# A change to a kernel

A Trainium2 kernel in raw Bass. Each change is traced through the code before it is run; then its result is given, and at the end why.

## The inputs

From the reference program:

~~~python
kernel_name = 'mk_xattn_ffn_d1_seqx_r4_2b2fab'
~~~

The reference program's inputs, by name, type and shape:

~~~text
x: float32 [16, 128, 256]
ctx_1024: float32 [16, 128, 256]
mask_Bx1x1xS2_ik0: int32 [16, 1, 1, 128]
mask_1x1xSxS2_ik0: int32 [1, 1, 128, 128]
L0_xattn_Wq: float32 [256, 256]
L0_xattn_bq: float32 [256]
L0_xattn_Wk: float32 [256, 256]
L0_xattn_bk: float32 [256]
L0_xattn_Wv: float32 [256, 256]
L0_xattn_bv: float32 [256]
L0_ffn_Ws1: float32 [256, 1024]
L0_ffn_bs1: float32 [1024]
L0_ffn_Ws2: float32 [512, 256]
L0_ffn_bs2: float32 [256]
L0_ffn_We1: float32 [12, 256, 1536]
L0_ffn_be1: float32 [12, 1536]
L0_ffn_We2: float32 [12, 768, 256]
L0_ffn_be2: float32 [12, 256]
L0_ffn_Wr: float32 [256, 12]
L0_ffn_br: float32 [12]
~~~

## The kernel

This version passes the check below. Parts that the changes do not touch are left out, as marked.

~~~python
import concourse.bass as bass
from concourse import mybir
P = 128
B, S, D = 16, 128, 256
H, HD = 16, 16
N = B * S
PAIRS = B // 2
E = 12
HR, HS = 3 * D, 2 * D
KC = D // P
TAU = 1.5
EPS = 1e-5
FILL = -1e30
TILES = N // P
SLOTS = (2 * N + (P - 1) * E + (E - 2)) // P
# ... lines 16 to 19 left out
VW = 2 * HD
ROWS = E + 2
BW = 2 * HR + D
SHARED_ROW, V_ROW = E, E + 1
C_ID, C_UP = 0, P
C_LOQ = 2 * P
C_LOB = C_LOQ + 1
C_ROW = C_LOB + 1
C_RANK = C_ROW + 1
C_SLOT = C_RANK + E
C_STEP = C_SLOT + SLOTS
C_ALL = C_STEP + E - 1
def build(nc, x_d, ctx_d, pad_d, sub_d, wq_d, wk_d, wv_d, bq_d, bk_d, bias_d, ws1_d, ws2_d, w1_d,
          w2_d, wr_d, br_d, const_d, out_d):
# ... lines 34 to 36 left out
    vec, act, pool, pe_ = nc.vector, nc.scalar, nc.gpsimd, nc.tensor
    xn2_dram = nc.dram_tensor("xn2_dram", (N, D), f32, kind="Internal").ap()
    rows_in = nc.dram_tensor("rows_in", (SLOTS * P, D), f32, kind="Internal").ap()
    rows_out = nc.dram_tensor("rows_out", (SLOTS * P, D), f32, kind="Internal").ap()
# ... lines 41 to 52 left out
    x_all = put("x_all", [P, TILES * D], f32)
    xn2_all = put("xn2_all", [P, TILES * D], f32)
    const = put("const", [P, C_ALL], f32)
    bias_tab = put("bias_tab", [2 * ROWS, BW], f32r)
    ident_b = put("ident_b", [P, P], bf16)
    upper_b = put("upper_b", [P, P], bf16)
    ones_b = put("ones_b", [P, P], bf16)
    sel_v = put("sel_v", [2 * ROWS, P], f32r)
    sel_s = put("sel_s", [2 * ROWS, P], f32r)
    sel_up = put("sel_up", [2 * ROWS, P], f32r)
    sel_down = put("sel_down", [2 * ROWS, P], f32r)
    wr = put("wr", [P, KC, E], f32)
    br = put("br", [P, E], f32)
    logits = put("logits", [P, TILES, E], f32)
    xrow = put("xrow", [P, D], f32)
    half = put("half", [P, 2], f32)
    eps = put("eps", [P, 2], f32)
# ... lines 70 to 81 left out
    tab_ring = put("tab_ring", [P, SLOTS], i32)
    tab_need = put("tab_need", [P, SLOTS], i32)
    tab_cum = put("tab_cum", [P, E], i32)
    sel_ind = put("sel_ind", [2 * ROWS, SLOTS], f32)
# ... lines 86 to 96 left out
    y_row = put("y_row", [P, D], f32)
    own = [at[0]]
    pad_b = put("pad_b", [P, B * S], i32, own)
    mask_b = put("mask_b", [P, B, S], bf16, own)
# ... lines 101 to 104 left out
    wqh = put("wqh", [P, KC, 512], f32r, low)
    wql = put("wql", [P, KC, 512], f32r, low)
    wkh = put("wkh", [P, KC, 512], f32r, low)
    wkl = put("wkl", [P, KC, 512], f32r, low)
    wvh = put("wvh", [P, KC, D], f32r, low)
    wvl = put("wvl", [P, KC, D], f32r, low)
# ... lines 111 to 115 left out
    v_sb = [put(f"v_sb{i}", [P, 2, H, VW], f32, low) for i in range(2)]
# ... lines 117 to 124 left out
    bqs = put("bqs", [P, 4], f32, wk1)
    bqc = put("bqc", [P, 4], f32, wk1)
    bks = put("bks", [P, 4], f32, wk1)
# ... lines 128 to 130 left out
    sub_b = put("sub_b", [P, S], i32, wk1)
    keep_s = put("keep_s", [P, S], f32, wk1)
    assert wk1[0] <= at[0]
    pro = [offset_of["stage1"]]
    wq_raw = put("wq_raw", [P, KC, 512], f32, pro)
    wk_raw = put("wk_raw", [P, KC, 512], f32, pro)
    wv_raw = put("wv_raw", [P, KC, D], f32, pro)
    pr2 = [offset_of["prob0"]]
    bias_raw = put("bias_raw", [2 * ROWS, BW], f32, pr2)
    pr3 = [offset_of["xn2_all"]]
    bias_cut = put("bias_cut", [2 * ROWS, BW], f32r, pr3)
    keep = put("keep", [P, B, S], f32, pr3)
    rt = [offset_of["pad_b"]]
# ... lines 144 to 158 left out
    past = put("past", [P, SLOTS, E - 1], f32, rt)
    past2 = put("past2", [P, SLOTS, E - 1], f32, rt)
    slot_e = put("slot_e", [P, SLOTS], f32, rt)
    slot_r = put("slot_r", [P, SLOTS], f32, rt)
# ... lines 163 to 165 left out
    ident = const[:, C_ID:C_ID + P]
# ... lines 167 to 170 left out
    step_bank = [ps_x[:, :], ps_t[:, 1, :]]
    assert len(step_bank) == 2
    def sem(name):
        return nc.alloc_semaphore(name)
    const_in, x_in, x_rest_in, ctx_in, wq_in, wk_in, wv_in = map(sem, (
        "const_in", "x_in", "x_rest_in", "ctx_in", "wq_in", "wk_in", "wv_in"))
    bias_in, mask_in, misc_in, zero_out, shared_in = map(sem, (
        "bias_in", "mask_in", "misc_in", "zero_out", "shared_in"))
    consts_ready, masks_ready, w_hi, w_ready, bias_cut_done, bias_ready = map(sem, (
        "consts_ready", "masks_ready", "w_hi", "w_ready", "bias_cut_done", "bias_ready"))
# ... lines 181 to 187 stand in the diff
    vstep, mstep, nstep, ln1_bn, pstep, pstep2, pconv = map(sem, (
        "vstep", "mstep", "nstep", "ln1_bn", "pstep", "pstep2", "pconv"))
    zero_ready = sem("zero_ready")
    chosen_ready, ranks_ready, tables_ready, rows_ready, scattered, ex_ready, gap_ready = map(sem, (
        "chosen_ready", "ranks_ready", "tables_ready", "rows_ready", "scattered", "ex_ready", "gap_ready"))
    xrow_in, xt_ready, xt_hi, xt_lo = map(sem, ("xrow_in", "xt_ready", "xt_hi", "xt_lo"))
    up_ready = [sem("up_ready0"), sem("up_ready1")]
    gelu_done = [sem("gelu_done0"), sem("gelu_done1")]
    hid_done = [sem("hid_done0"), sem("hid_done1")]
    ht_ready = [sem("ht_ready0"), sem("ht_ready1")]
    ht_hi = [sem("ht_hi0"), sem("ht_hi1")]
    ht_lo = [sem("ht_lo0"), sem("ht_lo1")]
    y_ready, y_done, y_out, sel_up_ready, sel_down_ready = map(sem, (
        "y_ready", "y_done", "y_out", "sel_up_ready", "sel_down_ready"))
    raw1_in, raw2_in, conv_hi, converted = map(sem, ("raw1_in", "raw2_in", "conv_hi", "converted"))
    gathered = [sem(f"gathered{t}") for t in range(TILES)]
    combined, stored = sem("combined"), sem("stored")
    PLAN = [["cT", "xT", "k0"], ["v", "k1"], ["r", "q0"], ["q1", "l"]]
# ... lines 206 to 216 left out
        body(0, 0, True, False)
        with eng.Fori(0, (PAIRS - 4) // 2) as i:
            body(i * 2 + 1, 1, False, False)
            body(i * 2 + 2, 0, False, False)
        body(PAIRS - 3, 1, False, False)
        body(PAIRS - 2, 0, False, False)
        body(PAIRS - 1, 1, False, True)
    UNITS = 4 * PAIRS
    PAIR_STEPS_END = 9 * (PAIRS - 1) + 5 + 2
    block = nc.Block()
# ... lines 227 to 246 stand in the diff
            sp.wait_ge(xb_ready, PROJ.index("cT") + 1)
            load_ctx(1)
            def save_xn2(q):
                sp.wait_ge(xn2_ready, q + 1)
                sp.dma_start(xn2_all[:, bass.ds(q * 2 * D, 2 * D)], xn2p[:, :, :].rearrange("p t d -> p (t d)")).then_inc(xn2_saved, 16)
                sp.dma_start(xn2_dram[bass.ds(q * 2 * P, 2 * P), :].rearrange("(t p) d -> p t d", p=P),
                             xn2p[:, :, :]).then_inc(xn2_saved, 16)
            def pair(p, par, first, last):
                if not last:
                    sp.wait_ge(xb_ready, index_of("cT", p, first, last) + 1)
# ... lines 257 to 260 left out
            with sp.Fori(0, (PAIRS - 4) // 2) as i:
# ... lines 262 to 267 left out
            def load_row(src, t, s):
                if not (isinstance(t, int) and t == 0):
                    sp.wait_ge(xt_ready, t)
                sp.dma_start(xrow[:, :], src[bass.ds(s * P, P), :]).then_inc(xrow_in, 16)
            sp.wait_ge(xn2_saved, 32 * PAIRS)
            load_row(xn2_dram, 0, 0)
            with sp.Fori(1, TILES) as s:
                load_row(xn2_dram, s, s)
            sp.wait_ge(scattered, 16 * 2 * TILES)
            def store_y(s):
                sp.wait_ge(y_done, TILES + s + 1)
                sp.dma_start(rows_out[bass.ds(s * P, P), :], y_row[:, :]).then_inc(y_out, 16)
            for s in range(3):
                load_row(rows_in, s + TILES, s)
            with sp.Fori(3, SLOTS) as s:
                store_y(s - 3)
                load_row(rows_in, s + TILES, s)
            for s in range(SLOTS - 3, SLOTS):
                store_y(s)
            for t in range(TILES):
                sp.wait_ge(combined, 2 * (t + 1))
                sp.dma_start(out_d[t * P:(t + 1) * P, :], x_all[:, t * D:(t + 1) * D]).then_inc(stored, 16)
            sp.wait_ge(stored, 16 * TILES)
        @block.tensor
        def _(pe):
            def transposes(dst, src, n):
                for c in range(KC):
                    for b in range(n):
                        last = pe_.transpose(dst[:, (c * n + b) * P:(c * n + b + 1) * P],
                                             src[:, b, c * P:(c + 1) * P], ident)
                return last
            def step(s, pp, par, idx, bank):
# ... lines 300 to 302 left out
                if s == "xT":
# ... lines 304 to 308 left out
                elif s[0] in "qk":
                    wh, wl, a = (wqh, wql, 0) if s[0] == "q" else (wkh, wkl, 1)
# ... lines 311 to 318 left out
                else:
                    for b in range(2):
                        n = 0
                        for t, w in ((aTh, wvh), (aTh, wvl), (aTl, wvh)):
# ... lines 323 to 326 left out
                        last = pe_.matmul(ps[:, b * D:(b + 1) * D], sel_v[:, :], bias_tab[:, 0:D],
                                          start=False, stop=True)
                last.then_inc(xb_ready, 1)
            def router(s, q, idx, bank):
# ... lines 331 to 335 left out
                else:
                    for b in range(2):
                        for c in range(KC):
                            last = pe_.matmul(ps[:, b * E:(b + 1) * E], xn2T[:, c, b * P:(b + 1) * P], wr[:, c, :],
                                              start=c == 0, stop=c == KC - 1)
                last.then_inc(xb_ready, 1)
            def scores(p, par, n):
# ... lines 343 to 346 left out
                for jj in range(2):
                    j = 2 * u + jj
                    pe_.matmul(ps_s[:, j, :].rearrange("p (g t) -> p g t", g=4), ident_b[:, :],
                               mask_b[:, bass.ds(p * 2 + b, 1), :].broadcast_to([P, 4, P]), start=True, stop=False)
                for jj in range(2):
                    j = 2 * u + jj
                    for g in range(4):
                        for k in (k_hi, k_lo):
                            last = pe_.matmul(ps_s[:, j, g * P:(g + 1) * P],
                                              q_st[par][32 * j:32 * j + 32, g, b * P:(b + 1) * P],
                                              k[par][32 * j:32 * j + 32, g, b * P:(b + 1) * P],
                                              start=False, stop=g == 3 and k is k_lo)
                last.then_inc(scores_ready, 1)
            def prob_transposes(U, n, jj):
# ... lines 361 to 363 left out
                for g in range(4):
                    last = pe_.transpose(ps_t[:, 0, g * P:(g + 1) * P], prob[n % 2][:, jj, g, :], ident)
                last.then_inc(pt_ready, 1)
            def values(U, n, par, batch, jj):
                b, u = n // 2, n % 2
                pe.wait_ge(pt_copied, 2 * U + jj + 1)
                if u == 0 and jj == 0 and not (isinstance(batch, int) and batch == 0):
                    pe.wait_ge(normed, batch)
                for g in range(4):
                    h = 4 * g + 2 * u + jj
                    j = 2 * u + jj
                    last = pe_.matmul(ps_o[32 * j:32 * j + VW, g * P:(g + 1) * P], v_sb[par][:, b, h, :],
                                      probT[:, jj, g, :], start=True, stop=True)
                last.then_inc(pv_done, 1)
            def out_transposes(batch):
                pe.wait_ge(ot_copied, batch + 1)
# ... lines 380 to 391 stand in the diff
                    if n == 0:
                        pe.wait_ge(xb_free, before(p, 0, 0, first, last))
                    scores(p, par, n)
                    rest = list(enumerate(steps(n, first, last)))
                    prev = not (first and n == 0)
                    pn, ppar, pbatch = (n - 1) % 4, par if n else 1 - par, p * 2 + (n - 1) // 2
                    def next_step():
                        if rest:
                            k, st = rest.pop(0)
                            idx, bank = before(p, n, k, first, last), before(par, n, k, first, last) % 2
                            if st in ("r", "l"):
                                router(st, p - 1, idx, bank)
                            else:
                                step(st, p + 1, 1 - par, idx, bank)
# ... lines 406 to 418 left out
            for jj in range(2):
                prob_transposes(UNITS - 1, 3, jj)
                values(UNITS - 1, 3, 1, B - 1, jj)
            out_transposes(B - 1)
            router("r", PAIRS - 1, PAIR_STEPS_END, PAIR_STEPS_END % 2)
            router("l", PAIRS - 1, PAIR_STEPS_END + 1, (PAIR_STEPS_END + 1) % 2)
            def up(t, s, u, routed, place):
# ... lines 426 to 434 left out
                for part in range(2):
# ... lines 436 to 443 left out
                    sel = sel_up if routed else sel_s
                    last = pe_.matmul(out, sel[:, :], bias_tab[:, lo_col:lo_col + half_w], start=False, stop=True)
# ... lines 446 to 448 left out
            def hid_transposes(t, u, routed):
# ... lines 450 to 453 left out
                for c in range(nch):
                    last = pe_.transpose(ps_t[:, u, c * P:(c + 1) * P], hid[u][:, c * P:(c + 1) * P], ident)
                last.then_inc(ht_ready[u], 1)
            def x_transposes(t):
# ... lines 458 to 460 left out
                for c in range(KC):
                    last = pe_.transpose(ps_x[:, c * P:(c + 1) * P], xrow[:, c * P:(c + 1) * P], ident)
                last.then_inc(xt_ready, 1)
            def down(t, s, routed, place):
# ... lines 465 to 480 left out
                sel = sel_down if routed else sel_s
                lo_col = 2 * HR if routed else 2 * HS
                pe_.matmul(ps_o[:, 0:D], sel[:, :], bias_tab[:, lo_col:lo_col + D], start=False, stop=True)\
                    .then_inc(y_ready, 1)
            pe.wait_ge(chosen_ready, 1)
            pe_.matmul(ps_o[:, 0:TILES * E], upper_b[:, :], chosen[:, :, :].rearrange("p t e -> p (t e)"),
                       start=True, stop=False)
            for j in range(TILES - 1):
                k = TILES - 1 - j
                pe_.matmul(ps_o[:, (j + 1) * E:TILES * E].rearrange("p (t e) -> p t e", e=E), ones_b[:, :],
                           chosen[:, j:j + 1, :].broadcast_to([P, k, E]), start=False, stop=j == TILES - 2)
            for j in range(TILES):
                last = pe_.matmul(ps_o[:, TILES * E:(TILES + 1) * E], ones_b[:, :], chosen[:, j, :],
# ... lines 494 to 528 left out
            turns = (SLOTS - 2) // TURN
# ... lines 530 to 535 left out
                    tile(s + TILES, s, True, place, prev, True)
                    prev = place
            prev = ring_place(turns * TURN)
            for s in range(turns * TURN + 1, SLOTS):
                place = ring_place(s)
                expert_ready(s)
                tile(s + TILES, s, True, place, prev, True, s == SLOTS - 1)
                prev = place
            hid_transposes(TILES + SLOTS - 1, 0, True)
            hid_transposes(TILES + SLOTS - 1, 1, True)
# ... lines 546 to 569 stand in the diff
                if s in ("xT", "cT"):
                    act.activation(aTh[s == "cT"][:, :, :], ps[:, :].rearrange("p (c n) -> p c n", c=KC),
                                   ACT.Identity).then_inc(xb_hi, 1)
                elif s[0] in "qk":
                    for gg in range(2):
                        g = 2 * int(s[1]) + gg
                        src = ps[:, gg * 256:(gg + 1) * 256]
                        if s[0] == "q":
                            last = act.activation(q_cut[:, g, :], src, ACT.Identity, bias=bqc[:, g:g + 1],
                                                  scale=const[:, C_LOQ:C_LOQ + 1])
                        else:
                            last = act.activation(k_hi[par][:, g, :], src, ACT.Identity, bias=bks[:, g:g + 1])
                    last.then_inc(xb_hi, 1)
                else:
                    sc.wait_ge(xb_free, idx)
                    act.activation(v_sb[par][:, :, :, 0:HD],
                                   ps[:, :].rearrange("p (b h d) -> p b h d", b=2, h=H), ACT.Identity)\
                        .then_inc(xb_free, 1)
            EXP_AT = 1
            def prob_copy(U, jj):
                sc.wait_ge(pt_ready, 2 * U + jj + 1)
                if not (isinstance(U, int) and U == 0):
                    sc.wait_ge(pv_done, 2 * U + jj - 1)
                act.activation(probT[:, jj, :, :], ps_t[:, 0, :].rearrange("p (g t) -> p g t", g=4),
                               ACT.Identity).then_inc(pt_copied, 1)
            def out_copy(batch):
                sc.wait_ge(pv_done, batch * 4 + 4)
                act.activation(outT[:, :], ps_o[:, :], ACT.Identity).then_inc(ot_copied, 1)
            def exp(U, n):
                sc.wait_ge(shifted, U + 1)
                act.activation(prob[n % 2][:, :, :, :], prob[n % 2][:, :, :, :], ACT.Exp, scale=1.0 / HD ** 0.5)\
                    .then_inc(exp_done, 1)
            def router(s, idx, bank):
                if s == "r":
                    ps = step_bank[bank]
                    sc.wait_ge(xb_ready, idx + 1)
                    sc.wait_ge(xb_free, idx)
# ... lines 607 to 612 stand in the diff
                    U = p * 4 + n - 1
                    rest = list(enumerate(steps(n, first, last)))
                    prev = not (first and n == 0)
                    def next_step():
                        if rest:
                            k, st = rest.pop(0)
                            idx, bank = before(p, n, k, first, last), before(par, n, k, first, last) % 2
                            if st in "rl":
                                router(st, idx, bank)
                            else:
                                step(st, p + 1, 1 - par, idx, bank)
# ... lines 624 to 636 left out
            each_pair(sc, pair)
            for jj in range(2):
                prob_copy(UNITS - 1, jj)
            out_copy(B - 1)
            router("r", PAIR_STEPS_END, PAIR_STEPS_END % 2)
            sc.wait_ge(gap_ready, 1)
            act.activation(ex[:, :], ex[:, :], ACT.Exp).then_inc(ex_ready, 1)
            def gelu(t, u, routed):
                half_w = (HR if routed else HS) // 2
                sc.wait_ge(up_ready[u], t + 1)
                if not (isinstance(t, int) and t == 0):
                    sc.wait_ge(hid_done[u], t)
                act.activation(gel[u][:, 0:half_w], ps_s[:, 2 * u + 1, 0:half_w], ACT.Gelu)\
                    .then_inc(gelu_done[u], 1)
            def hid_hi(t, u, routed):
                nch = (HR if routed else HS) // 2 // P
                sc.wait_ge(ht_ready[u], t + 1)
                if not (isinstance(t, int) and t == 0):
                    sc.wait_ge(y_ready, t)
                act.activation(hTh[u][:, 0:nch, :], ps_t[:, u, 0:nch * P].rearrange("p (c n) -> p c n", c=nch),
                               ACT.Identity).then_inc(ht_hi[u], 1)
            def x_hi(t):
                sc.wait_ge(xt_ready, t + 1)
                if not (isinstance(t, int) and t == 0):
                    sc.wait_ge(up_ready[1], t)
                act.activation(xTh[:, :, :], ps_x[:, 0:D].rearrange("p (c n) -> p c n", c=KC), ACT.Identity)\
                    .then_inc(xt_hi, 1)
            def pick_up(s):
                if not (isinstance(s, int) and s == 0):
                    sc.wait_ge(up_ready[1], s + TILES)
                act.activation(sel_up[:, :], sel_ind[:, bass.ds(s, 1)].broadcast_to([2 * ROWS, P]), ACT.Identity)\
                    .then_inc(sel_up_ready, 1)
            def pick_down(s):
                if not (isinstance(s, int) and s == 0):
                    sc.wait_ge(y_ready, s + TILES)
                act.activation(sel_down[:, :], sel_ind[:, bass.ds(s, 1)].broadcast_to([2 * ROWS, P]), ACT.Identity)\
# ... lines 673 to 688 left out
            with sc.Fori(1, TILES) as s:
                tile(s, s, False, False)
            sc.wait_ge(tables_ready, 1)
            pick_up(0)
            tile(TILES, 0, True, False)
            with sc.Fori(1, SLOTS - 1) as s:
                tile(s + TILES, s, True, True)
            tile(TILES + SLOTS - 1, SLOTS - 1, True, True, True)
            hid_hi(TILES + SLOTS - 1, 0, True)
            hid_hi(TILES + SLOTS - 1, 1, True)
            pick_down(SLOTS - 1)
        @block.vector
        def _(ve):
            own_steps = [0]
            def chain(ins):
# ... lines 704 to 733 stand in the diff
                ve.wait_ge(ln1_bn, pp * 2 + 2)
                vec.memset(tick[:, :], 0.0)
                for b in range(2):
                    last = vec.bn_aggr(mv1[:, b, :], bn1[:, b, :])
                last.then_inc(ln1_var, 1)
            def ln1_apply(pp):
                ve.wait_ge(ln1_rs, pp + 1)
                for b in range(2):
# ... lines 742 to 754 stand in the diff
                    ve.wait_ge(xb_hi, hi_idx + 1)
                if s in ("xT", "cT"):
                    a = int(s == "cT")
                    vec.tensor_tensor(aTl[a][:, :, :], ps[:, :].rearrange("p (c n) -> p c n", c=KC),
                                      aTh[a][:, :, :].bitcast(f32), ALU.subtract).then_inc(xb_free, 1)
                elif s[0] in "qk":
                    for gg in range(2):
                        g = 2 * int(s[1]) + gg
                        src = ps[:, gg * 256:(gg + 1) * 256]
                        if s[0] == "q":
                            last = vec.scalar_tensor_tensor(q_st[par][:, g, :], src, bqs[:, g:g + 1],
                                                            q_cut[:, g, :].bitcast(f32), ALU.add, ALU.subtract)
                        else:
                            last = vec.scalar_tensor_tensor(k_lo[par][:, g, :], src, bks[:, g:g + 1],
                                                            k_hi[par][:, g, :].bitcast(f32), ALU.add, ALU.subtract)
                    last.then_inc(xb_free, 1)
            def router(s, q, idx, bank):
                ps = step_bank[bank]
                if s == "l":
                    ve.wait_ge(xb_ready, idx + 1)
                    vec.tensor_tensor(logits[:, bass.ds(q * 2, 2), :], ps[:, 0:2 * E].rearrange("p (t e) -> p t e", e=E),
# ... lines 776 to 798 stand in the diff
                src = ps_s[:, 2 * u:2 * u + 2, :].rearrange("p j (g t) -> p j g t", g=4)
                if not (isinstance(U, int) and U == 0):
                    ve.wait_ge(shifted, U)
                vec.tensor_reduce(nmax[:, :, :], src, AX.X, ALU.max, negate=True).then_inc(maxed, 1)
                ve.wait_ge(maxed, U + 1)
                if not (isinstance(U, int) and U < 2):
                    ve.wait_ge(pt_ready, 2 * (U - 1))
                vec.tensor_tensor(prob[n % 2][:, :, :, :], src,
                                  nmax[:, :, :].rearrange("p j (g o) -> p j g o", o=1).broadcast_to([P, 2, 4, P]), ALU.add)\
                    .then_inc(shifted, 1)
            def norm(p, b):
                ve.wait_ge(ot_ready, p * 2 + b + 1)
                o = ps_o[:, :].rearrange("p (h d) -> p h d", d=VW)
                vec.reciprocal(rden[:, :], o[:, :, HD]).then_inc(nstep, 1)
                ve.wait_ge(nstep, (p * 2 + b) * 2 + 1)
                vec.tensor_tensor(att[:, :].rearrange("p (h d) -> p h d", d=HD), o[:, :, 0:HD],
                                  rden[:, :].rearrange("p (h o) -> p h o", o=1).broadcast_to([P, H, HD]), ALU.mult)\
                    .then_inc(normed, 1)
            def residual(p, b):
                ve.wait_ge(normed, p * 2 + b + 1)
                xs = x_all[:, bass.ds((p * 2 + b) * D, D)]
                vec.tensor_tensor(xs, xs, att[:, :], ALU.add).then_inc(added, 1)
                ve.wait_ge(added, p * 2 + b + 1)
# ... lines 822 to 829 left out
            def ln2_apply(q):
# ... lines 831 to 833 left out
                for b in range(2):
                    last = vec.tensor_scalar(xn2p[:, b, :], x_all[:, bass.ds((q * 2 + b) * D, D)], mv2[:, b, 0:1],
                                             rs2[:, b:b + 1], ALU.subtract, ALU.mult)
                last.then_inc(xn2_ready, 1)
            def pair(p, par, first, last):
                for n in range(4):
# ... lines 840 to 845 left out
                    for k, st in enumerate(steps(n, first, last)):
                        idx = before(p, n, k, first, last)
                        bank = before(par, n, k, first, last) % 2
                        if st in ("r", "l"):
                            router(st, p - 1, idx, bank)
                        else:
                            step(st, p + 1, 1 - par, idx, (p + 1) * len(HI) + (HI.index(st) if st in HI else 0), bank)
# ... lines 853 to 860 left out
                    if n == 3 and further:
                        ve.wait_ge(xb_ready, index_of("xT", p, first, last) + 1)
                        ln1_apply(p + 2)
# ... lines 864 to 870 left out
            def over_experts(a):
                return a.rearrange("p (t o) -> p t o", o=1).broadcast_to(three)
            rank = const[:, C_RANK:C_RANK + E].rearrange("p (o e) -> p o e", o=1).broadcast_to(three)
            ve.wait_ge(xb_free, PAIR_STEPS_END + 2)
            chain(vec.tensor_scalar(lg[:, :, :], logits[:, :, :], 1.0 / TAU, None, ALU.mult))
            for k, pick in ((0, pick1), (1, pick2)):
                chain(vec.tensor_reduce(top[:, k, :], lg[:, :, :], AX.X, ALU.max))
                chain(vec.tensor_tensor(eq[:, :, :], lg[:, :, :], over_experts(top[:, k, :]), ALU.is_equal))
                chain(vec.tensor_tensor(eq[:, :, :], eq[:, :, :], rank, ALU.mult))
                chain(vec.tensor_reduce(best[:, :], eq[:, :, :], AX.X, ALU.max))
                chain(vec.tensor_tensor(pick[:, :, :], rank, over_experts(best[:, :]), ALU.is_equal))
                if k == 0:
                    chain(vec.scalar_tensor_tensor(lg[:, :, :], pick[:, :, :], FILL, lg[:, :, :], ALU.mult, ALU.add))
            vec.tensor_tensor(ex[:, :], top[:, 1, :], top[:, 0, :], ALU.subtract).then_inc(gap_ready, 1)
            vec.tensor_tensor(chosen[:, :, :], pick1[:, :, :], pick2[:, :, :], ALU.add).then_inc(chosen_ready, 1)
# ... lines 886 to 888 left out
            chain(vec.tensor_scalar(cnt_i[:, :], tot, float(P - 1), None, ALU.add))
            chain(vec.tensor_scalar(cnt_s[:, :], cnt_i[:, :], 7, None, ALU.logical_shift_right))
            chain(vec.tensor_scalar(tiles_e[:, :], cnt_s[:, :], 1.0, None, ALU.max))
            chain(vec.tensor_tensor_scan(cum_e[:, :], ones_e[:, :], tiles_e[:, :], 0.0, ALU.mult, ALU.add))
            chain(vec.tensor_tensor(base_e[:, :], cum_e[:, :], tiles_e[:, :], ALU.subtract))
            chain(vec.tensor_scalar(base_e[:, :], base_e[:, :], float(P), None, ALU.mult))
            chain(vec.tensor_tensor(pos[:, :, :], ps_o[:, 0:TILES * E].rearrange("p (t e) -> p t e", e=E),
                                    base_e[:, :].rearrange("p (o e) -> p o e", o=1).broadcast_to(three), ALU.add))
            for k, pick in ((0, pick1), (1, pick2)):
                chain(vec.tensor_tensor(eq[:, :, :], pos[:, :, :], pick[:, :, :], ALU.mult))
                chain(vec.tensor_reduce(best[:, :], eq[:, :, :], AX.X, ALU.add))
# ... lines 900 to 903 left out
            wide = [P, SLOTS, E - 1]
            vec.tensor_scalar(tab_cum[:, :], cum_e[:, :], float(TILES), None, ALU.add)
            chain(vec.tensor_tensor(past[:, :, :],
                                    const[:, C_SLOT:C_SLOT + SLOTS].rearrange("p (s o) -> p s o", o=1).broadcast_to(wide),
                                    cum_e[:, 0:E - 1].rearrange("p (o e) -> p o e", o=1).broadcast_to(wide), ALU.is_ge))
            chain(vec.tensor_reduce(slot_e[:, :], past[:, :, :], AX.X, ALU.add))
            chain(vec.tensor_tensor(past2[:, :, :], past[:, :, :],
                                    const[:, C_STEP:C_STEP + E - 1].rearrange("p (o e) -> p o e", o=1).broadcast_to(wide),
                                    ALU.mult))
            chain(vec.tensor_reduce(slot_r[:, :], past2[:, :, :], AX.X, ALU.add))
            vec.tensor_copy(tab_ring[:, :], slot_r[:, :])
            vec.tensor_scalar(tab_need[:, :], slot_e[:, :], 2.0, None, ALU.add)
            vec.tensor_scalar(sel_ind[:, :], slot_e[0:2 * ROWS, :], const[0:2 * ROWS, C_ROW:C_ROW + 1], None, ALU.is_equal)\
                .then_inc(tables_ready, 1)
            ve.wait_ge(ex_ready, 1)
            chain(vec.tensor_scalar(top[:, 0, :], ex[:, :], 1.0, None, ALU.add))
            chain(vec.reciprocal(w_top[:, 0, :], top[:, 0, :]))
            chain(vec.tensor_tensor(w_top[:, 1, :], w_top[:, 0, :], ex[:, :], ALU.mult))
            def gate(t, u, routed):
# ... lines 923 to 926 left out
                vec.tensor_tensor(hid[u][:, 0:half_w], ps_s[:, 2 * u, 0:half_w], gel[u][:, 0:half_w], ALU.mult)\
                    .then_inc(hid_done[u], 1)
            def hid_lo(t, u, routed):
                nch = (HR if routed else HS) // 2 // P
                ve.wait_ge(ht_hi[u], t + 1)
                vec.tensor_tensor(hTl[u][:, 0:nch, :], ps_t[:, u, 0:nch * P].rearrange("p (c n) -> p c n", c=nch),
                                  hTh[u][:, 0:nch, :].bitcast(f32), ALU.subtract).then_inc(ht_lo[u], 1)
            def x_lo(t):
                ve.wait_ge(xt_hi, t + 1)
                vec.tensor_tensor(xTl[:, :, :], ps_x[:, 0:D].rearrange("p (c n) -> p c n", c=KC),
                                  xTh[:, :, :].bitcast(f32), ALU.subtract).then_inc(xt_lo, 1)
            def y_copy(t, s, routed):
                ve.wait_ge(y_ready, t + 1)
                if routed:
                    if not (isinstance(s, int) and s == 0):
                        ve.wait_ge(y_out, 16 * s)
                    vec.tensor_copy(y_row[:, :], ps_o[:, 0:D]).then_inc(y_done, 1)
                else:
                    a = x_all[:, bass.ds(s * D, D)]
                    vec.tensor_tensor(a, ps_o[:, 0:D], a, ALU.add).then_inc(y_done, 1)
# ... lines 947 to 962 left out
            with ve.Fori(1, SLOTS - 1) as s:
                tile(s + TILES, s, True, True)
            tile(TILES + SLOTS - 1, SLOTS - 1, True, True, True)
            hid_lo(TILES + SLOTS - 1, 0, True)
            hid_lo(TILES + SLOTS - 1, 1, True)
            y_copy(TILES + SLOTS - 1, SLOTS - 1, True)
            for t in range(TILES):
                ve.wait_ge(gathered[t], 32)
                a = x_all[:, t * D:(t + 1) * D]
                for k in range(2):
                    vec.scalar_tensor_tensor(a, gath[:, t, k, :], w_top[:, k, t:t + 1], a, ALU.mult, ALU.add)\
                        .then_inc(combined, 1)
                    ve.wait_ge(combined, 2 * t + k + 1)
        @block.gpsimd
        def _(gp):
            def rstd(var_sem, out_sem, mv, ve_t, rs_t, q, step_sem):
                gp.wait_ge(var_sem, q + 1)
                pool.tensor_tensor(ve_t[:, :], mv[:, :, 1], eps[:, :], ALU.add).then_inc(step_sem, 1)
                gp.wait_ge(step_sem, q + 1)
                pool.tensor_tensor(rs_t[:, :], ve_t[:, :], half[:, :], ALU.pow).then_inc(out_sem, 1)
            def convert(src, hi_ap, lo_ap, count):
# ... lines 984 to 990 stand in the diff
            SH = RING - 1
            convert(stage1[:, 0:W1S], ring[:, SH, 0:W1S], ring[:, SH, W1S:2 * W1S], 1)
            convert(stage2[:, 0:W2S], ring[:, SH, 2 * W1S:2 * W1S + W2S],
                    ring[:, SH, 2 * W1S + W2S:2 * W1S + 2 * W2S], 2).then_inc(converted, 1)
            def load_raw1(e):
                gp.dma_start(stage1[:, :].rearrange("p (c n) -> p c n", c=KC),
                             w1_d[e, :, :].rearrange("(c p) n -> p c n", p=P)).then_inc(raw1_in, 16)
            def load_raw2(e):
                gp.dma_start(stage2[:, :].rearrange("p (c n) -> p c n", n=D),
                             w2_d[e, :, :].rearrange("(c p) n -> p c n", p=P)).then_inc(raw2_in, 16)
            gp.wait_ge(converted, 1)
            load_raw1(0)
            load_raw2(0)
            def pair(p, par, first, last):
# ... lines 1005 to 1008 left out
            each_pair(gp, pair)
            rstd(ln2_var, ln2_rs, mv2, ve2, rs2, PAIRS - 1, pstep2)
            def expert(e):
                r = e % RING
                gp.wait_ge(raw1_in, 16 * (e + 1))
                convert(stage1[:, :], ring[:, r, 0:W1R], ring[:, r, W1R:2 * W1R], 2 * e + 3).then_inc(pconv, 1)
                gp.wait_ge(pconv, e + 1)
                if e + 1 < E:
                    load_raw1(e + 1)
                gp.wait_ge(raw2_in, 16 * (e + 1))
                convert(stage2[:, :], ring[:, r, 2 * W1R:2 * W1R + W2R], ring[:, r, 2 * W1R + W2R:], 2 * e + 4)\
                    .then_inc(converted, 1)
                gp.wait_ge(converted, e + 2)
                if e + 1 < E:
                    load_raw2(e + 1)
            gp.wait_ge(pv_done, 2 * UNITS)
            gp.wait_ge(normed, B)
            gp.wait_ge(xb_free, PAIR_STEPS_END + 2)
            expert(0)
            gp.wait_ge(rows_ready, 1)
            gp.wait_ge(zero_out, 16)
            gp.wait_ge(xn2_saved, 32 * PAIRS)
            for t in range(TILES):
                for k in range(2):
                    gp.indirect_dma_start(
                        out=rows_in, out_offset=bass.IndirectOffsetOnAxis(ap=idx_top[:, k, t:t + 1], axis=0),
                        in_=xn2_all[:, t * D:(t + 1) * D], in_offset=None).then_inc(scattered, 16)
            expert(1)
            gp.wait_ge(tables_ready, 1)
            for e in range(2, E):
                if e == 2:
                    gp.wait_ge(y_done, TILES)
                else:
                    done = gp.value_load(tab_cum[0:1, e - RING:e - RING + 1], min_val=1, max_val=SLOTS + TILES)
                    gp.wait_ge(y_done, done)
                    pool.tensor_tensor(ptick[:, :], half[:, 0:1], half[:, 0:1], ALU.add)
                expert(e)
            gp.wait_ge(y_done, TILES + SLOTS)
            gp.wait_ge(y_out, 16 * SLOTS)
            for t in range(TILES):
                for k in range(2):
                    gp.indirect_dma_start(
# ... lines 1051 to 1053 left out
def kernel(**inputs):
# ... lines 1055 to 1060 left out
    def heads(w):
        v = w.reshape(w.shape[:-1] + (4, 4, 1, HD))
        return np.ascontiguousarray(np.broadcast_to(v, w.shape[:-1] + (4, 4, 2, HD)))
# ... lines 1064 to 1068 left out
    bias = np.zeros((2, ROWS, BW), np.float32)
    bias[:, :E, :2 * HR] = arr("L0_ffn_be1")
    bias[:, :E, 2 * HR:] = arr("L0_ffn_be2")
    bias[:, SHARED_ROW, :2 * HS] = arr("L0_ffn_bs1")
    bias[:, SHARED_ROW, 2 * HS:2 * HS + D] = arr("L0_ffn_bs2")
    bias[:, V_ROW, :D] = arr("L0_xattn_bv")
    c = np.zeros((P, C_ALL), np.float32)
    c[:, C_ID:C_ID + P] = np.eye(P)
    c[:, C_UP:C_UP + P] = np.triu(np.ones((P, P)), 1)
    c[:, C_LOQ] = np.arange(P) % 32 >= HD
    c[:, C_LOB] = np.arange(P) >= ROWS
    c[:, C_ROW] = np.arange(P) % ROWS
    c[:, C_RANK:C_RANK + E] = E - np.arange(E)
    c[:, C_SLOT:C_SLOT + SLOTS] = np.arange(SLOTS)
    c[:, C_STEP:C_STEP + E - 1] = (np.arange(E - 1) + 1) % RING - np.arange(E - 1) % RING
    arrays = {
        "x": arr("x").reshape(N, D), "ctx": arr("ctx_1024").reshape(N, D),
        "pad": arr("mask_Bx1x1xS2_ik0").reshape(B * S).astype(np.int32),
        "sub": arr("mask_1x1xSxS2_ik0").reshape(S, S).astype(np.int32),
        "wq": wq, "wk": wk, "wv": wv, "bq": bq, "bk": bk, "bias": bias.reshape(2 * ROWS, BW),
        "ws1": arr("L0_ffn_Ws1"), "ws2": arr("L0_ffn_Ws2"), "w1": arr("L0_ffn_We1"), "w2": arr("L0_ffn_We2"),
        "wr": arr("L0_ffn_Wr"), "br": arr("L0_ffn_br"), "consts": c,
# ... lines 1091 to 1097 left out
    return r.results[0]["out_0"].reshape(B, S, D)
~~~

## The check

Each version is built for the chip and then run in the instruction-level simulator with its race detector on. The run must end, and the outputs must be finite and agree with the reference within bounds. A version can fail by a data race, a semaphore race, a deadlock, NaN or inf, wrong values, a read of memory that it has not written, or a refusal by the build. The simulator fills memory that was never written with NaN and refuses most reads of bytes that still belong to an earlier tile. The race detector takes semaphore waits and drains, with what follows from them, as order. Queue order serves between TensorE's matmuls and transposes, except in the row-tile case below; on another engine it does not order a compute instruction's write after an earlier compute instruction's read, whatever the distance. It also counts as data races, when nothing orders them, two engines on one PSUM bank and 32-partition quadrant, reads included; two matmuls from different row tiles of one tiling mode into one bank and quadrant; and two Pool instructions in which different Q7 cores both read or both write the same 16 partitions, the cores being counted from each operand's start partition. A wait on an engine's compute instruction covers its earlier compute instructions. Most reads of SBUF or PSUM bytes last written under another tensor's name are refused, padding included.

## Change 1, to the kernel above

~~~diff
--- before.py
+++ after.py
@@ -181,7 +181,8 @@
     scores_ready, shifted, maxed, exp_done, pt_ready, pt_copied, pv_done, normed = map(sem, (
         "scores_ready", "shifted", "maxed", "exp_done", "pt_ready", "pt_copied", "pv_done", "normed"))
     ot_copied, ot_ready = sem("ot_copied"), sem("ot_ready")
-    added = sem("added")
+    added, idents_ready, setup_ready = sem("added"), sem("idents_ready"), sem("setup_ready")
+    v_ones = sem("v_ones")
     xb_ready, xb_hi, xb_free, ln1_var, ln1_rs, ln2_var, ln2_rs, xn1_ready, xn2_ready, xn2_saved = map(sem, (
         "xb_ready", "xb_hi", "xb_free", "ln1_var", "ln1_rs", "ln2_var", "ln2_rs", "xn1_ready",
         "xn2_ready", "xn2_saved"))
@@ -227,20 +228,23 @@
     with block:
         @block.sync
         def _(sp):
-            sp.dma_start(const[:, :], const_d).then_inc(const_in, 16)
-            sp.dma_start(x_all[:, 0:4 * D].rearrange("p (t d) -> p t d", d=D),
-                         x_d[0:4 * P, :].rearrange("(t p) d -> p t d", p=P)).then_inc(x_in, 16)
+            sp.dma_start(x_all[:, 0:2 * D].rearrange("p (t d) -> p t d", d=D),
+                         x_d[0:2 * P, :].rearrange("(t p) d -> p t d", p=P)).then_inc(x_in, 16)
             sp.dma_start(cbuf[:, :, :], ctx_d[0:2 * P, :].rearrange("(t p) d -> p t d", p=P)).then_inc(ctx_in, 16)
-            sp.dma_start(wq_raw[:, :, :], wq_d.rearrange("(c p) n -> p c n", p=P)).then_inc(wq_in, 16)
             sp.dma_start(wk_raw[:, :, :], wk_d.rearrange("(c p) n -> p c n", p=P)).then_inc(wk_in, 16)
             sp.dma_start(wv_raw[:, :, :], wv_d.rearrange("(c p) n -> p c n", p=P)).then_inc(wv_in, 16)
-            sp.dma_start(x_all[:, 4 * D:].rearrange("p (t d) -> p t d", d=D),
-                         x_d[4 * P:, :].rearrange("(t p) d -> p t d", p=P)).then_inc(x_rest_in, 16)
+            sp.dma_start(wq_raw[:, :, :], wq_d.rearrange("(c p) n -> p c n", p=P)).then_inc(wq_in, 16)
+            sp.dma_start(pad_b[:, :], pad_d.partition_broadcast(P)).then_inc(mask_in, 16)
+            sp.dma_start(x_all[:, 2 * D:].rearrange("p (t d) -> p t d", d=D),
+                         x_d[2 * P:, :].rearrange("(t p) d -> p t d", p=P)).then_inc(x_rest_in, 16)
             sp.wait_ge(w_ready, 3)
             sp.dma_start(stage1[:, 0:W1S].rearrange("p (c n) -> p c n", c=KC),
                          ws1_d.rearrange("(c p) n -> p c n", p=P)).then_inc(shared_in, 16)
             sp.dma_start(stage2[:, 0:W2S].rearrange("p (c n) -> p c n", n=D),
                          ws2_d.rearrange("(c p) n -> p c n", p=P)).then_inc(shared_in, 16)
+            sp.wait_ge(zero_ready, 1)
+            sp.dma_start(rows_in.rearrange("(s p) d -> p s d", p=P),
+                         y_row[:, :].rearrange("p (o d) -> p o d", o=1).broadcast_to([P, SLOTS, D])).then_inc(zero_out, 16)
             def load_ctx(pp):
                 sp.dma_start(cbuf[:, :, :], ctx_d[bass.ds(pp * 2 * P, 2 * P), :]
                              .rearrange("(t p) d -> p t d", p=P)).then_inc(ctx_in, 16)
@@ -380,12 +384,20 @@
                 for g in range(4):
                     last = pe_.transpose(ps_o[:, g * P:(g + 1) * P], outT[:, g * P:(g + 1) * P], ident)
                 last.then_inc(ot_ready, 1)
-            pe.wait_ge(consts_ready, 1)
-            pe.wait_ge(w_ready, 3)
-            pe.wait_ge(bias_ready, 1)
+            pe.wait_ge(const_in, 16)
             for k, s in enumerate(PROJ):
+                if s == "xT":
+                    pe.wait_ge(idents_ready, 1)
+                if s == "k0":
+                    pe.wait_ge(w_ready, 1)
+                if s == "v":
+                    pe.wait_ge(w_ready, 2)
+                    pe.wait_ge(bias_ready, 1)
+                if s == "q0":
+                    pe.wait_ge(w_ready, 3)
                 step(s, 0, 0, k, k % 2)
             pe.wait_ge(masks_ready, 1)
+            pe.wait_ge(v_ones, 2)
             pe.wait_ge(misc_in, 16 * 4)
             def pair(p, par, first, last):
                 for n in range(4):
@@ -546,24 +558,19 @@
             down(TILES + SLOTS - 1, SLOTS - 1, True, place)
         @block.scalar
         def _(sc):
+            sc.dma_start(const[:, :], const_d).then_inc(const_in, 16)
             sc.dma_start(bias_raw[:, :], bias_d).then_inc(bias_in, 16)
-            sc.dma_start(pad_b[:, :], pad_d.partition_broadcast(P)).then_inc(mask_in, 16)
+            sc.dma_start(bks[:, :], bk_d).then_inc(misc_in, 16)
+            sc.dma_start(bqs[:, :], bq_d).then_inc(misc_in, 16)
             sc.dma_start(sub_b[:, :], sub_d).then_inc(mask_in, 16)
-            sc.dma_start(bqs[:, :], bq_d).then_inc(misc_in, 16)
-            sc.dma_start(bks[:, :], bk_d).then_inc(misc_in, 16)
             sc.dma_start(wr[:, :, :], wr_d.rearrange("(c p) n -> p c n", p=P)).then_inc(misc_in, 16)
             sc.dma_start(br[:, :], br_d.partition_broadcast(P)).then_inc(misc_in, 16)
-            sc.wait_ge(zero_ready, 1)
-            sc.dma_start(rows_in.rearrange("(s p) d -> p s d", p=P),
-                         y_row[:, :].rearrange("p (o d) -> p o d", o=1).broadcast_to([P, SLOTS, D])).then_inc(zero_out, 16)
-            sc.wait_ge(wq_in, 16)
-            act.activation(wqh[:, :, :], wq_raw[:, :, :], ACT.Identity).then_inc(w_hi, 1)
-            sc.wait_ge(wk_in, 16)
-            act.activation(wkh[:, :, :], wk_raw[:, :, :], ACT.Identity).then_inc(w_hi, 1)
-            sc.wait_ge(wv_in, 16)
-            act.activation(wvh[:, :, :], wv_raw[:, :, :], ACT.Identity).then_inc(w_hi, 1)
-            sc.wait_ge(consts_ready, 1)
-            sc.wait_ge(misc_in, 64)
+            sc.wait_ge(const_in, 16)
+            act.activation(ident_b[:, :], ident, ACT.Identity)
+            act.activation(upper_b[:, :], const[:, C_UP:C_UP + P], ACT.Identity).then_inc(idents_ready, 1)
+            def weights_hi(hi, raw, loaded):
+                sc.wait_ge(loaded, 16)
+                act.activation(hi[:, :, :], raw[:, :, :], ACT.Identity).then_inc(w_hi, 1)
             def step(s, pp, par, idx, bank):
                 ps = step_bank[bank]
                 sc.wait_ge(xb_ready, idx + 1)
@@ -607,6 +614,13 @@
                     act.activation(xn2T[:, :, :], ps[:, :].rearrange("p (c n) -> p c n", c=KC), ACT.Identity)\
                         .then_inc(xb_free, 1)
             for k, s in enumerate(PROJ):
+                if k == 1:
+                    weights_hi(wkh, wk_raw, wk_in)
+                if s == "v":
+                    weights_hi(wvh, wv_raw, wv_in)
+                    weights_hi(wqh, wq_raw, wq_in)
+                if s == "q0":
+                    sc.wait_ge(consts_ready, 1)
                 step(s, 0, 0, k, k % 2)
             def pair(p, par, first, last):
                 for n in range(4):
@@ -704,30 +718,6 @@
                 own_steps[0] += 1
                 ins.then_inc(vstep, 1)
                 ve.wait_ge(vstep, own_steps[0])
-            vec.memset(y_row[:, :], 0.0).then_inc(zero_ready, 1)
-            vec.memset(half[:, :], -0.5)
-            vec.memset(eps[:, :], EPS)
-            vec.memset(ones_b[:, :], 1.0)
-            for par in range(2):
-                vec.memset(v_sb[par][:, :, :, HD:VW], 0.0).then_inc(mstep, 1)
-            ve.wait_ge(mstep, 2)
-            for par in range(2):
-                vec.memset(v_sb[par][:, :, :, HD:HD + 1], 1.0)
-            ve.wait_ge(const_in, 16)
-            vec.tensor_copy(ident_b[:, :], const[:, C_ID:C_ID + P])
-            vec.tensor_copy(upper_b[:, :], const[:, C_UP:C_UP + P])
-            for t, row in ((sel_v, V_ROW), (sel_s, SHARED_ROW)):
-                vec.tensor_scalar(t[:, :], const[0:2 * ROWS, C_ROW:C_ROW + 1].broadcast_to([2 * ROWS, P]), float(row), None,
-                                  ALU.is_equal)
-            ve.wait_ge(misc_in, 64)
-            vec.tensor_scalar(bqc[:, :], bqs[:, :], const[:, C_LOQ:C_LOQ + 1], None, ALU.mult)\
-                .then_inc(consts_ready, 1)
-            ve.wait_ge(bias_in, 16)
-            vec.tensor_scalar(bias_cut[:, :], bias_raw[:, :], const[0:2 * ROWS, C_LOB:C_LOB + 1], None, ALU.mult)\
-                .then_inc(bias_cut_done, 1)
-            ve.wait_ge(bias_cut_done, 1)
-            vec.tensor_tensor(bias_tab[:, :], bias_raw[:, :], bias_cut[:, :].bitcast(f32), ALU.subtract)\
-                .then_inc(bias_ready, 1)
             def ln1_stats(pp):
                 for b in range(2):
                     vec.bn_stats(bn1[:, b, :], x_all[:, bass.ds((pp * 2 + b) * D, D)]).then_inc(ln1_bn, 1)
@@ -742,13 +732,26 @@
                     last = vec.tensor_scalar(xn1[:, b, :], x_all[:, bass.ds((pp * 2 + b) * D, D)], mv1[:, b, 0:1],
                                              rs1[:, b:b + 1], ALU.subtract, ALU.mult)
                 last.then_inc(xn1_ready, 1)
+            vec.memset(half[:, :], -0.5)
+            vec.memset(eps[:, :], EPS).then_inc(setup_ready, 1)
+            vec.memset(y_row[:, :], 0.0).then_inc(zero_ready, 1)
             ve.wait_ge(x_in, 16)
             ln1_stats(0)
-            for n, (lo, raw, hi) in enumerate(((wql, wq_raw, wqh), (wkl, wk_raw, wkh), (wvl, wv_raw, wvh))):
+            vec.memset(ones_b[:, :], 1.0)
+            ve.wait_ge(const_in, 16)
+            for t, row in ((sel_v, V_ROW), (sel_s, SHARED_ROW)):
+                vec.tensor_scalar(t[:, :], const[0:2 * ROWS, C_ROW:C_ROW + 1].broadcast_to([2 * ROWS, P]), float(row), None,
+                                  ALU.is_equal)
+            ve.wait_ge(bias_in, 16)
+            vec.tensor_scalar(bias_cut[:, :], bias_raw[:, :], const[0:2 * ROWS, C_LOB:C_LOB + 1], None, ALU.mult)\
+                .then_inc(bias_cut_done, 1)
+            ln1_apply(0)
+            ve.wait_ge(bias_cut_done, 1)
+            vec.tensor_tensor(bias_tab[:, :], bias_raw[:, :], bias_cut[:, :].bitcast(f32), ALU.subtract)\
+                .then_inc(bias_ready, 1)
+            def weights_lo(lo, raw, hi, n):
                 ve.wait_ge(w_hi, n + 1)
                 vec.tensor_tensor(lo[:, :, :], raw[:, :, :], hi[:, :, :].bitcast(f32), ALU.subtract).then_inc(w_ready, 1)
-                if n == 0:
-                    ln1_apply(0)
             def step(s, pp, par, idx, hi_idx, bank):
                 ps = step_bank[bank]
                 if s in HI:
@@ -776,23 +779,33 @@
                                       br[:, :].rearrange("p (o e) -> p o e", o=1).broadcast_to([P, 2, E]), ALU.add)\
                         .then_inc(xb_free, 1)
             for k, s in enumerate(PROJ):
+                if s == "xT":
+                    weights_lo(wkl, wk_raw, wkh, 0)
+                if s == "v":
+                    weights_lo(wvl, wv_raw, wvh, 1)
+                    weights_lo(wql, wq_raw, wqh, 2)
+                    ve.wait_ge(misc_in, 64)
+                    vec.tensor_scalar(bqc[:, :], bqs[:, :], const[:, C_LOQ:C_LOQ + 1], None, ALU.mult)\
+                        .then_inc(consts_ready, 1)
                 step(s, 0, 0, k, HI.index(s) if s in HI else 0, k % 2)
-                if s == "xT":
+                if s == "v":
+                    ve.wait_ge(mask_in, 32)
+                    vec.tensor_scalar(keep[:, :, :].rearrange("p b t -> p (b t)"), pad_b[:, :], 0.0, None, ALU.not_equal)\
+                        .then_inc(mstep, 1)
+                    vec.tensor_scalar(keep_s[:, :], sub_b[:, :], 0.0, None, ALU.not_equal).then_inc(mstep, 1)
+                    ve.wait_ge(mstep, 2)
+                    vec.tensor_tensor(keep[:, :, :], keep[:, :, :],
+                                      keep_s[:, :].rearrange("p (o t) -> p o t", o=1).broadcast_to([P, B, S]), ALU.mult)\
+                        .then_inc(mstep, 1)
+                    ve.wait_ge(mstep, 3)
+                    vec.tensor_scalar(mask_b[:, :, :], keep[:, :, :], -FILL, FILL, ALU.mult, ALU.add).then_inc(masks_ready, 1)
+                if s == "k1":
+                    for par in range(2):
+                        vec.memset(v_sb[par][:, :, :, HD + 1:VW], 0.0)
+                        vec.memset(v_sb[par][:, :, :, HD:HD + 1], 1.0).then_inc(v_ones, 1)
+                    ve.wait_ge(x_rest_in, 16)
                     ln1_stats(1)
-                    ve.wait_ge(xb_ready, k + 1)
                     ln1_apply(1)
-            ve.wait_ge(mask_in, 32)
-            vec.tensor_scalar(keep[:, :, :].rearrange("p b t -> p (b t)"), pad_b[:, :], 0.0, None, ALU.not_equal)\
-                .then_inc(mstep, 1)
-            vec.tensor_scalar(keep_s[:, :], sub_b[:, :], 0.0, None, ALU.not_equal).then_inc(mstep, 1)
-            ve.wait_ge(mstep, 4)
-            ve.wait_ge(bias_ready, 1)
-            vec.tensor_tensor(keep[:, :, :], keep[:, :, :],
-                              keep_s[:, :].rearrange("p (o t) -> p o t", o=1).broadcast_to([P, B, S]), ALU.mult)\
-                .then_inc(mstep, 1)
-            ve.wait_ge(mstep, 5)
-            vec.tensor_scalar(mask_b[:, :, :], keep[:, :, :], -FILL, FILL, ALU.mult, ALU.add).then_inc(masks_ready, 1)
-            ve.wait_ge(x_rest_in, 16)
             def softmax_shift(U, n):
                 u = n % 2
                 ve.wait_ge(scores_ready, U + 1)
@@ -984,7 +997,7 @@
                 pool.tensor_scalar(hi_ap, src, 1.0, 0.0, ALU.mult, ALU.add).then_inc(conv_hi, 1)
                 gp.wait_ge(conv_hi, count)
                 return pool.tensor_tensor(lo_ap, src, hi_ap.bitcast(f32), ALU.subtract)
-            gp.wait_ge(consts_ready, 1)
+            gp.wait_ge(setup_ready, 1)
             rstd(ln1_var, ln1_rs, mv1, ve1, rs1, 0, pstep)
             rstd(ln1_var, ln1_rs, mv1, ve1, rs1, 1, pstep)
             gp.wait_ge(shared_in, 32)
~~~

### Trace

1. The diff, hunk by hunk.
   - Semaphores `idents_ready`, `setup_ready` and `v_ones` are added.
   - Sync: the `const` load leaves. `x_all` splits at tile 2 instead of 4. The weight loads go k, v, q. `pad_b` arrives here, and the zero fill of `rows_in` from `y_row` comes after the stage loads.
   - Tensor: one block of waits becomes waits inside the `PROJ` loop, plus a `v_ones` wait.
   - Scalar, DMAs: it loads `const`, then the small tensors with `bks` first.
   - Scalar, compute: it makes `ident_b` and `upper_b`. The casts become `weights_hi`. The waits on `consts_ready` and `misc_in` at the head are deleted, and `consts_ready` comes back before `q0`.
   - Vector: the setup block is removed and spread out. `weights_lo`, `bqc`, the masks, the `v_sb` memsets and LN1 of pair 1 now sit inside the `PROJ` loop.
   - Pool: it starts on `setup_ready`.

2. Loads of `x_all`. Does LN1 of pair 1 read tiles that the first load no longer brings? `ln1_stats(0)` reads tiles 0 and 1 after `x_in` 16, and that DMA brings 0:2*D. `ln1_stats(1)` reads tiles 2 and 3, now in the second load, and `ve.wait_ge(x_rest_in, 16)` stands just before it. Covered.

3. Zero fill. `y_row` is memset with `.then_inc(zero_ready, 1)`, and Sync waits for 1. The earlier `w_ready` 3 wait on Sync needs only ACT and Vector steps fed by loads that Sync has already issued. The second context load is not needed for those, so no cycle forms there.

4. Raw weights and stage buffers. `wq_raw`, `wk_raw` and `wv_raw` start at stage1's bytes. The three `w_ready` increments come from the k, v and q subtractions, each behind its `w_hi` count of 1, 2 or 3. ACT makes the casts in the same k, v, q order. At 3 all raw reads on both engines are over, so the stage DMA is ordered.

5. First trips of the projection. The `PROJ` definition is left out; `PLAN` and the waits on `w_ready` 1, 2, 3 indicate cT, xT, k0, v, k1, q0, q1.
   - k=0: PE transposes cT after `const_in`; ACT copies; Vector subtracts.
   - k=1: ACT casts `wkh` and raises `w_hi` to 1, then serves xT. Vector waits for that 1, writes `wkl`, raises `w_ready` to 1 and serves xT. PE's xT needs `idents_ready`, which ACT raised before its loop.
   - k=2: PE's k0 passes `w_ready` 1.
   - k=3: ACT casts v and q before waiting for PE. Vector makes `w_ready` 2 and 3, so PE's v proceeds.

   No cycle is visible.

6. LN1 setup. Pool reads `half` and `eps`; `setup_ready` rides on the second memset and covers the first. For pair 1, `bn_aggr` rewrites `mv1` after `ve.wait_ge(ln1_bn, 4)`, whose increments follow `ln1_apply(0)` on Vector, so that read is ordered. Rewriting `bn1` follows `ln1_rs` 1, which followed `ln1_var` 1. `ln1_apply(1)` overwrites `xn1` after Vector's xT step waited on `xb_hi`, which ACT raised after PE finished xT. These hold.

7. Bias table. `bias_ready` follows `bias_cut_done`, and it covers `sel_v`, which Vector wrote earlier; PE waits for it before v. The deleted Vector wait on `bias_ready` also guarded `bias_raw` against `prob0`, which starts at the same bytes. The first softmax write waits on `scores_ready`, from PE, which waited on `bias_ready`. That closes it.

8. Masks and ones. `mstep` now counts 1, 2, 3, with waits 2 and 3, and only Vector raises it. `mask_in` is waited for at its full 32. `keep` starts 7168 bytes past the start of `xn2_all`, after `bias_cut`, and ends at 15360 of 16384. `v_sb` columns HD and HD+1:VW are disjoint from ACT's 0:HD, and PE waits `v_ones` 2 before the first pair. Sound.

9. Biases on ACT. Before the change `sc.wait_ge(misc_in, 64)` preceded every `step`. That line is gone. In k0, ACT executes `act.activation(k_hi[par][:, g, :], src, ACT.Identity, bias=bks[:, g:g + 1])`. What orders the `bks` DMA, which increments `misc_in`, before this read?
   - ACT's own waits up to there are `const_in`, `wk_in`, and `xb_ready` counts. `consts_ready` comes only at q0.
   - ACT waits `xb_ready` 3 from PE's k0. PE had waited `const_in`, `idents_ready` and `w_ready` 1; its `misc_in` wait is after the loop.
   - Vector, behind `w_ready` 1, had waited `x_in`, `const_in`, `bias_in`, LN1's Pool result and `w_hi` 1. Its `misc_in` 64 wait is in the `s == "v"` branch, after k0.

   None of these covers `misc_in`.

10. Does issuing from ACT's own queue help? The Trainium skill's DMA page says that completion is not FIFO per issuing engine and that the ordering available is the full completion semaphore. `bias_in` belongs to a different DMA, issued before `bks`, so it says nothing about it. Vector's k0 step has the same hole: `scalar_tensor_tensor(k_lo..., src, bks[:, g:g + 1], ...)` runs before its `misc_in` wait.

11. The q side: `bqc` is written after `misc_in` 64 and ACT waits `consts_ready` before q0; Vector's `bqs` reads come later still. PE waits `misc_in` before the router needs `wr`. Only `bks` is exposed.

12. Weighing. The small `bks` load will probably have landed long before k0, so values, NaN or an unwritten read are unlikely to show. The DMA write and the reads on ACT and Vector still have no order on any path through the printed waits, whatever the schedule. The left-out PE lines of `step` could hide a wait, but the diff does not alter them and the printed code gives no sign of one. The forecast is a data race on `bks`.

Verdict before the run: it fails with a data race (chance of passing: 7 in 100).

### Result

The version failed with a data race.

~~~text
RaceCondition: Single-core race (core 0)
READ(bks_127) without proper synchronization with prior op WRITE(bks_127) that updates misc_in to 16, but this READ only waited on misc_in >= 0. The prior op is SDMA packets on HWDGE queue of Activation (qActDynamicHW) engines 0,1,2,3,4,5,6,7,8,9,10,11,12,13,14,15 (#2 on engine 0).
Prior Instruction I-4302 : ACT DMACopy out=[dt.float32@bks_127_set:[[4, 128], [1, 4]]] in=[dt.float32@in_bk_set:[[4, 128], [1, 4]]] queue=qActDynamicHW mode=Copy oob_is_err=True cce_op=AluOpType.bypass single_packet=False ant_dge_precooked=True  update:S[misc_in]+=16
Current Instruction I-4317 : ACT Activation wait:S[xb_ready]>=3 out=[dt.float32r@k_hi0_112_set:[[1024, 128], [1, 256]]] in=[dt.float32@ps_x_set:[[512, 128], [1, 256]], dt.float32@bks_127_set:[[4, 128], [1, 1]], 1, 0] func=ActivationFunctionType.Identity 
~~~

## Trying a fix

Step 9 found this fault. The message's WRITE of `bks_127` is the `bks` load on ACT's queue; the READ is k0's activation into `k_hi0_112`, with `xb_ready` >= 3 but `misc_in` >= 0. The reads of `bks` on ACT and Vector each need the full 64 behind them, since four loads share `misc_in`; a wait on each engine before k0 gives that.

~~~diff
--- before.py
+++ after.py
@@ -622,4 +622,6 @@
                 if s == "q0":
                     sc.wait_ge(consts_ready, 1)
+                if s == "k0":
+                    sc.wait_ge(misc_in, 64)
                 step(s, 0, 0, k, k % 2)
             def pair(p, par, first, last):
@@ -788,4 +790,6 @@
                     vec.tensor_scalar(bqc[:, :], bqs[:, :], const[:, C_LOQ:C_LOQ + 1], None, ALU.mult)\
                         .then_inc(consts_ready, 1)
+                if s == "k0":
+                    ve.wait_ge(misc_in, 64)
                 step(s, 0, 0, k, HI.index(s) if s in HI else 0, k % 2)
                 if s == "v":
~~~

Both readers of `bks` now wait for all four loads before k0, and k1 follows. All four are issued by ACT ahead of any compute, so the new waits can form no cycle, and no count changes. The early casts, LN1 of pair 0 and the two input transposes stay free of `misc_in`. What remains is a second race among the moved setup steps that the first one hid, perhaps in a left-out overlay; the printed waits show none. Chance of passing: 84 in 100.

The patched version passed the check.

The pass confirms that waiting for 64 on ACT and Vector before k0 removes the race, and shows no second fault behind it; the patched version was not run on a chip. The patch cures the fault. It adds more order than `bks` needs: k0 also waits for `bqs`, `wr` and `br`, as do the v and q casts behind it on ACT. Vector's later `misc_in` wait is now redundant. Vector's new wait was not tested alone.

## Why change 1 failed

The rule is in the Trainium skill's page on DMA: only the full completion semaphore orders a DMA's data, and issue on the same queue does not. In the passing kernel `sc.wait_ge(misc_in, 64)` stood before ACT's projection loop, and Vector's own wait came before its steps.

A chip has the same hole: a late load would put stale bytes into the k bias. How often that happens is not run.

The trace in hindsight. The forecast was right, and by the real cause. Steps 9 and 10 decided it, and both hold. No message shows Vector's k0 read, named in step 10; the patched version waits there too. Step 3 is false where it says that Sync's `w_ready` 3 wait needs only ACT and Vector steps fed by loads that Sync issued: Vector raises the second and third counts only after its steps before v, which need PE's steps, Pool's LN1 result and ACT's own loads of `const` and `bias_raw`; its finding of no cycle stands. Step 5 rested on the left-out `PROJ` definition, inferred from `PLAN` and the `w_ready` waits; the message's `xb_ready` of 3 fits k0 as the third step. Step 12 rested on the left-out PE lines of `step`, and the first result shows that no wait there closes the hole.

To carry over. When a startup wait on a DMA's semaphore is deleted or moved later, list every operand that the DMAs behind it load, small bias columns included, and check that each engine's first read still follows a wait for the full count, its own or one on another engine that a later signal passes on.
